# A change to a kernel

A Trainium2 kernel in Tile for eight cores. Each change is traced through the code before it is run; then its result is given, and at the end why.

## The inputs

From the reference program:

~~~python
kernel_name = 'mk_perceiver_d1_seqx_r4_394631'
~~~

The reference program's inputs, by name, type and shape, before any split over the cores:

~~~text
x: bfloat16 [128, 32, 256]
ctx_768: bfloat16 [128, 257, 192]
L0_xattn_Wq: bfloat16 [256, 512]
L0_xattn_Wk: bfloat16 [192, 512]
L0_xattn_Wv: bfloat16 [192, 512]
L0_xattn_Wo: bfloat16 [512, 256]
L0_xattn_bo: bfloat16 [256]
L0_attn_ln_g: bfloat16 [256]
L0_attn_ln_b: bfloat16 [256]
L0_attn_Wx: bfloat16 [256, 256]
L0_attn_Ww: bfloat16 [256, 256]
L0_attn_bw: bfloat16 [256]
L0_attn_Wk: bfloat16 [256, 256]
L0_attn_Wv: bfloat16 [256, 256]
L0_attn_Wr: bfloat16 [256, 256]
L0_attn_Wo: bfloat16 [256, 256]
L0_ffn_U1: bfloat16 [256, 64]
L0_ffn_V1: bfloat16 [64, 1024]
L0_ffn_b1: bfloat16 [1024]
L0_ffn_U2: bfloat16 [1024, 64]
L0_ffn_V2: bfloat16 [64, 256]
L0_ffn_b2: bfloat16 [256]
~~~

## The kernel

This version passes the check below.

~~~python
import numpy as np
import ml_dtypes
import concourse.bass as bass
from concourse import mybir
BF = mybir.dt.bfloat16
F32 = mybir.dt.float32
U32 = mybir.dt.uint32
AF = mybir.ActivationFunctionType
OP = mybir.AluOpType
EPS = 1e-5
def input_shard_spec():
    s = ("core_a", "core_b", "hbm")
    return {"x": (s, None, None), "ctx_768": (s, None, None)}
def _consts():
    ident = np.eye(128)
    mr = np.zeros((128, 256))
    mk = np.zeros((128, 256))
    sel = np.zeros((128, 256))
    for b in range(4):
        o = 32 * b
        for i in range(16):
            t = 16 + i
            c = b * 16 + i
            mr[o + 16:o + t + 1, c] = -1
            sel[o + t, c] = -1
            mk[o + i + 1:o + 16, c] = -1
        for k in range(2):
            m = 8 + 16 * k
            for i in range(8):
                c = 64 + b * 16 + k * 8 + i
                mr[o + m:o + m + i + 1, c] = -1
                sel[o + m + i, c] = -1
                s = m - 8 + i
                mk[o + s + 1:o + m, c] = -1
        for t in range(32):
            m = (t // 8) * 8 + 4
            c = 128 + b * 32 + t
            sel[o + t, c] = -1
            if t >= m:
                mr[o + m:o + t + 1, c] = -1
                mk[o + m:o + t + 1, c] = 1
            else:
                mr[o + t + 1:o + m, c] = 1
                mk[o + t + 1:o + m, c] = -1
    big = np.concatenate([mr, mk, sel], axis=1)
    selz = np.zeros((128, 8, 64))
    maskl = np.zeros((128, 4, 32))
    maskv = np.zeros((128, 8))
    for h in range(8):
        selz[64, h] = 1
        for b in range(4):
            selz[96 + h * 4 + b, h] = 1
            maskl[96 + h * 4 + b, b] = 1
            for g in range(4):
                maskv[g * 32 + h * 4 + b, h] = 1
    maskk = np.zeros((128, 4, 8, 4))
    for t in range(4):
        for half in range(2):
            maskk[64 * half:64 * half + 64, t, 2 * t + half, :] = 1
    e0 = np.zeros((128, 128))
    e0[0] = 1
    allc = np.concatenate([ident, big, selz.reshape(128, 512), maskl.reshape(128, 128), maskv,
                           maskk.reshape(128, 128), e0], axis=1).astype(ml_dtypes.bfloat16)
    dm = np.zeros((128, 2, 32), np.float32)
    for b in range(4):
        for s in range(32):
            for t in range(s, (s // 8) * 8 + 8):
                dm[32 * b + s, :, t] = 1
    return allc, dm.reshape(128, 64)
def kernel(tc, ins, outs):
    nc = tc.nc
    out = outs[0]
    allc_np, dm_np = _consts()
    allc_d = nc.inline_tensor(allc_np, name="allc_tbl")
    dm_d = nc.inline_tensor(dm_np, name="dm_tbl")
    NCC = allc_np.shape[1]
    with tc.sbuf_pool(name="w", bufs=1) as wp, tc.sbuf_pool(name="a", bufs=2) as ap, \
            tc.psum_pool(name="ps", bufs=1) as pp:
        V, S, G, T = nc.vector, nc.scalar, nc.gpsimd, nc.tensor
        def W(shape, dt, name):
            return wp.tile(shape, dt, name=name)
        def MM(shape, dt, name, tag="ma"):
            return pp.tile(shape, dt, name=name, tag=tag, bufs=2)
        S.preload_act_table_set("natural_log_exp_and_others")
        x_sb = W([128, 4, 256], BF, "x_sb")
        nc.sync.dma_start(out=x_sb[:], in_=ins["x"][:, :, :].flatten_outer_dims().rearrange("(g p) d -> p g d", p=128))
        ident = W([128, 128], BF, "ident")
        nc.scalar.dma_start(out=ident[:], in_=allc_d[:, 0:128])
        wk = W([128, 2, 512], BF, "wk")
        wq = W([128, 2, 512], BF, "wq")
        nc.sync.dma_start(out=wq[:], in_=ins["L0_xattn_Wq"][:, :].rearrange("(k p) c -> p k c", p=128))
        nc.scalar.dma_start(out=wk[:, 0, :], in_=ins["L0_xattn_Wk"][0:128, :])
        nc.scalar.dma_start(out=wk[0:64, 1, :], in_=ins["L0_xattn_Wk"][128:192, :])
        ctx = W([128, 16, 2, 256], BF, "ctx")
        cd = ins["ctx_768"]
        q2 = W([128, 16, 8, 32], BF, "q2")
        cl = W([16, 256], BF, "cl")
        V.memset(cl[:, 192:256], 0.0)
        V.memset(wk[64:128, 1, :], 0.0)
        for b0 in range(0, 16, 4):
            V.memset(ctx[:, b0:b0 + 4, :, 192:256], 1.0)
        V.memset(q2[64:128, 0:4], 0.0)
        def load_ctx(g):
            n = 2 if g == 0 else 4
            for b in range(4 * g, 4 * g + 4, n):
                for j in range(2):
                    nc.sync.dma_start(out=ctx[:, b:b + n, j, 0:192],
                                      in_=cd[b:b + n, j:256:2, :].rearrange("b p d -> p b d"))
        load_ctx(0)
        nc.scalar.dma_start(out=cl[:, 0:192], in_=cd[:, 256, :])
        tb = W([128, 904], BF, "tb")
        nc.sync.dma_start(out=tb[:], in_=allc_d[:, 896:1800])
        klbd = W([128, 4, 4, 128], BF, "klbd")
        G.memset(klbd[:, :, :, 0:96], 0.0)
        wv1 = W([128, 512], BF, "wv1")
        nc.sync.dma_start(out=wv1[:], in_=ins["L0_xattn_Wv"][0:128, :])
        wv2 = W([128, 512], BF, "wv2")
        w2x = W([128, 4, 512], BF, "w2x")
        G.memset(wv2[64:128], 0.0)
        G.memset(w2x[64:96], 0.0)
        nc.sync.dma_start(out=wv2[0:64, :], in_=ins["L0_xattn_Wv"][128:192, :])
        nc.sync.dma_start(out=w2x[0:64], in_=ins["L0_xattn_Wv"][128:192, :].unsqueeze(1).to_broadcast([64, 4, 512]))
        wo = W([128, 4, 256], BF, "wo")
        nc.sync.dma_start(out=wo[:], in_=ins["L0_xattn_Wo"][:, :].rearrange("(t p) d -> p t d", p=128))
        bo = W([128, 256], BF, "bo")
        nc.sync.dma_start(out=bo[:], in_=ins["L0_xattn_bo"][:].partition_broadcast(128))
        load_ctx(1)
        ws = {}
        def load_ws(n):
            ws[n] = W([128, 2, 256], BF, "a" + n)
            nc.sync.dma_start(out=ws[n][:], in_=ins["L0_attn_" + n][:, :].rearrange("(k p) c -> p k c", p=128))
        for n in ("Wx", "Ww", "Wr"):
            load_ws(n)
        lng = W([128, 2], BF, "lng")
        lnb = W([128, 2], BF, "lnb")
        nc.sync.dma_start(out=lng[:], in_=ins["L0_attn_ln_g"][:].rearrange("(k p) -> p k", p=128))
        nc.sync.dma_start(out=lnb[:], in_=ins["L0_attn_ln_b"][:].rearrange("(k p) -> p k", p=128))
        bw = W([128, 256], BF, "bw")
        G.memset(bw[:], 0.0)
        nc.sync.dma_start(out=bw[0:1, :], in_=ins["L0_attn_bw"][:].unsqueeze(0))
        mm_ = W([128, 768], BF, "mm_")
        load_ws("Wk")
        load_ws("Wv")
        nc.sync.dma_start(out=mm_[:], in_=allc_d[:, 128:896])
        G.memset(q2[64:128, 4:16], 0.0)
        dm = W([128, 64], F32, "dm")
        nc.sync.dma_start(out=dm[:], in_=dm_d[:, :])
        load_ws("Wo")
        load_ctx(2)
        load_ctx(3)
        u1 = W([128, 2, 128], BF, "u1")
        v1 = W([65, 1024], BF, "v1")
        u2 = W([128, 8, 128], BF, "u2")
        v2 = W([65, 256], BF, "v2")
        PT = W([65, 4, 128], BF, "PT")
        QT = W([65, 4, 128], BF, "QT")
        def load_ffn():
            G.memset(u1[:], 0.0)
            G.memset(u2[:], 0.0)
            G.memset(PT[64:65], 1.0)
            G.memset(QT[64:65], 1.0)
            nc.gpsimd.dma_start(out=u1[:, :, 0:64], in_=ins["L0_ffn_U1"][:, :].rearrange("(k p) c -> p k c", p=128))
            nc.gpsimd.dma_start(out=v1[0:64, :], in_=ins["L0_ffn_V1"][:, :])
            nc.gpsimd.dma_start(out=v1[64:65, :], in_=ins["L0_ffn_b1"][:].unsqueeze(0))
            nc.gpsimd.dma_start(out=u2[:, :, 0:64], in_=ins["L0_ffn_U2"][:, :].rearrange("(k p) c -> p k c", p=128))
            nc.gpsimd.dma_start(out=v2[0:64, :], in_=ins["L0_ffn_V2"][:, :])
            nc.gpsimd.dma_start(out=v2[64:65, :], in_=ins["L0_ffn_b2"][:].unsqueeze(0))
        mrk = mm_[:, 0:512]
        msel = mm_[:, 512:768]
        selz = tb[:, 0:512].rearrange("p (h c) -> p h c", h=8)
        maskl = tb[:, 512:640]
        maskv = tb[:, 640:648]
        maskk = tb[:, 648:776].rearrange("p (t h b) -> p t h b", t=4, h=8)
        e0 = tb[:, 776:904]
        NB = 2
        K16 = [W([128, 2, 4, 32], BF, "K16_%d" % i) for i in range(NB)]
        K80 = [W([128, 2, 4, 32], BF, "K80_%d" % i) for i in range(NB)]
        K81 = [W([128, 2, 4, 32], BF, "K81_%d" % i) for i in range(NB)]
        Ac = [W([128, 2, 2, 32], BF, "Ac_%d" % i) for i in range(NB)]
        Abd = [W([128, 2, 2, 4, 32], BF, "Abd_%d" % i) for i in range(NB)]
        def rec_zero():
          for i in range(NB):
            for z in (K16[i], K80[i], K81[i], Ac[i], Abd[i]):
                G.memset(z[:], 0.0)
        def layernorm(src, dst, pre, fold2=False):
            st = ap.tile([128, 6], F32, name=pre + "st")
            V.bn_stats(out=st[:], in_=src)
            mv = ap.tile([128, 2], F32, name=pre + "mv")
            V.bn_aggr(out=mv[:], in_=st[:])
            lv = ap.tile([128, 1], F32, name=pre + "lv")
            vv = ap.tile([128, 1], F32, name=pre + "vv")
            if fold2:
                V.tensor_scalar(vv[:], mv[:, 1:2], 1.0 + EPS, EPS * EPS, OP.mult, OP.add)
            else:
                V.tensor_scalar(vv[:], mv[:, 1:2], EPS, None, OP.add)
            S.activation(lv[:], vv[:], AF.Ln)
            rs = ap.tile([128, 1], F32, name=pre + "rs")
            S.activation(rs[:], lv[:], AF.Exp, scale=-0.5)
            V.tensor_scalar(dst, src, mv[:, 0:1], rs[:], OP.subtract, OP.mult)
        qT = W([128, 4, 512], BF, "qT")
        q1 = W([128, 16, 8, 32], BF, "q1")
        wkT = W([128, 4, 256], BF, "wkT")
        def queries(g):
            xn = ap.tile([128, 256], BF, name="xn")
            layernorm(x_sb[:, g, :], xn[:], "l1")
            xnT_ps = MM([128, 2, 128], BF, "xnT_ps")
            for k in range(2):
                T.transpose(xnT_ps[:, k, :], xn[:, k * 128:(k + 1) * 128], ident[:])
            xnT = ap.tile([128, 2, 128], BF, name="xnT")
            V.tensor_copy(xnT[:], xnT_ps[:])
            if g == 0:
                wkT_ps = MM([128, 4, 2, 128], BF, "wkT_ps", tag="st")
                for t in range(4):
                    for k in range(2):
                        T.transpose(wkT_ps[:, t, k, :], wk[:, k, t * 128:(t + 1) * 128], ident[:])
                S.copy(wkT[:], wkT_ps[:].rearrange("p t k c -> p t (k c)"))
            q_ps = MM([128, 4, 128], F32, "q_ps")
            for t in range(4):
                for k in range(2):
                    T.matmul(q_ps[:, t, :], wq[:, k, t * 128:(t + 1) * 128], xnT[:, k, :], start=(k == 0), stop=(k == 1))
            qs = qT[:, :, g * 128:(g + 1) * 128]
            S.copy(qs, q_ps[:])
            for k in range(2):
                p1 = [MM([128, 4, 128], F32, "qp%d" % half) for half in range(2)]
                for t in range(4):
                    for half in range(2):
                        r = slice(64 * half, 64 * half + 64)
                        T.matmul(p1[half][:, t, :], wkT[r, t, k * 128:(k + 1) * 128], qs[r, t, :], start=True, stop=True)
                for half in range(2):
                    n = 128 if k == 0 else 64
                    o = (q1 if k == 0 else q2)[0:n, 4 * g:4 * g + 4, half:8:2, :].rearrange("p b t s -> p t b s")
                    i_ = p1[half][0:n].rearrange("p t (b s) -> p t b s", b=4)
                    (V.tensor_copy if half == 0 else S.copy)(o, i_)
        queries(0)
        clT_ps = MM([128, 2, 16], BF, "clT_ps", tag="mr")
        for k in range(2):
            T.transpose(clT_ps[:, k, :], cl[:, k * 128:(k + 1) * 128], ident[0:16, 0:16])
        clT = W([128, 2, 16], BF, "clT")
        V.tensor_copy(clT[:], clT_ps[:])
        clTx = W([128, 2, 4, 8, 4], BF, "clTx")
        for k in range(2):
            V.tensor_copy(clTx[:, k], clT[:, k].rearrange("p (g b) -> p g b", g=4).unsqueeze(2).to_broadcast([128, 4, 8, 4]))
        kl_ps = MM([128, 4, 16], F32, "kl_ps", tag="mr")
        for t in range(4):
            for k in range(2):
                T.matmul(kl_ps[:, t, :], wk[:, k, t * 128:(t + 1) * 128], clT[:, k, :], start=(k == 0), stop=(k == 1))
        kl = W([128, 4, 16], BF, "kl")
        V.tensor_copy(kl[:], kl_ps[:])
        for g in range(4):
            V.tensor_tensor(klbd[:, g, :, 96:128].rearrange("p t (h b) -> p t h b", h=8),
                            kl[:, :, 4 * g:4 * g + 4].unsqueeze(2).to_broadcast([128, 4, 8, 4]),
                            maskk, OP.mult)
        vl_ps = MM([128, 512], F32, "vl_ps", tag="mr")
        T.matmul(vl_ps[:], clTx[:, 0].rearrange("p g h b -> p (g h b)"), wv1[:], start=True, stop=False)
        T.matmul(vl_ps[:], clTx[:, 1].rearrange("p g h b -> p (g h b)"), wv2[:], start=False, stop=True)
        vl = W([128, 512], BF, "vl")
        V.tensor_tensor(vl[:].rearrange("p (h c) -> p h c", h=8), vl_ps[:].rearrange("p (h c) -> p h c", h=8),
                        maskv.unsqueeze(2).to_broadcast([128, 8, 64]), OP.mult)
        for g in range(4):
            nc.sync.dma_start(out=w2x[96:128, g, :], in_=vl[32 * g:32 * g + 32, :])
        lngf = W([128, 2], F32, "lngf")
        lnbf = W([128, 2], F32, "lnbf")
        wzr = W([128, 2, 512], BF, "wzr")
        xb = W([128, 4, 256], F32, "xb")
        def weights():
            G.tensor_copy(lngf[:], lng[:])
            G.tensor_copy(lnbf[:], lnb[:])
            wxT_ps = MM([128, 2, 2, 128], BF, "wxT_ps", tag="mr")
            for k in range(2):
                for m in range(2):
                    T.transpose(wxT_ps[:, m, k, :], ws["Wx"][:, k, m * 128:(m + 1) * 128], ident[:])
            wxT = W([128, 2, 256], BF, "wxT")
            V.tensor_copy(wxT[:], wxT_ps[:].rearrange("p m k c -> p m (k c)"))
            wxw_ps = MM([128, 2, 256], F32, "wxw_ps", tag="mr")
            for k in range(2):
                for m in range(2):
                    T.matmul(wxw_ps[:, k, :], wxT[:, m, k * 128:(k + 1) * 128], ws["Ww"][:, m, :], start=(m == 0), stop=(m == 1))
            V.tensor_copy(wzr[:, :, 0:256], wxw_ps[:])
            G.tensor_scalar(wzr[:, :, 256:512], ws["Wr"][:], -1.0, None, OP.mult)
        every = W([128, 8, 1024], BF, "every")
        osb = W([128, 4, 256], BF, "osb")
        def attention(g, hook=None):
            G.tensor_tensor(xb[:, g, :], x_sb[:, g, :], bo[:], OP.add)
            U1 = ap.tile([128, 8, 128], BF, name="U1")
            U2 = ap.tile([128, 8, 128], BF, name="U2")
            sl = MM([128, 128], F32, "sl")
            for t in range(4):
                T.matmul(sl[:], klbd[:, g, t, :], qT[:, t, g * 128:(g + 1) * 128], start=(t == 0), stop=(t == 3))
            pl = ap.tile([128, 128], BF, name="pl")
            S.activation(pl[96:128], sl[96:128], AF.Exp, scale=0.125)
            plm = ap.tile([128, 128], BF, name="plm")
            G.tensor_tensor(plm[96:128], pl[96:128], maskl[96:128], OP.mult)
            G.tensor_copy(U2[96:128], plm[96:128].unsqueeze(1).to_broadcast([32, 8, 128]))
            for b in range(4):
                bb = 4 * g + b
                if b % 2 == 0:
                    ct_ps = pp.tile([128, 2, 2, 256], BF, name="ct_ps", tag="ct", bufs=1)
                    ctT2 = ap.tile([128, 2, 2, 256], BF, name="ctT2", bufs=3)
                    for b2 in range(2):
                        for j in range(2):
                            for k in range(2):
                                T.transpose(ct_ps[:, b2, k, j * 128:(j + 1) * 128],
                                            ctx[:, bb + b2, j, k * 128:(k + 1) * 128], ident[:])
                    V.tensor_copy(ctT2[:], ct_ps[:])
                ctT = ctT2[:, b % 2]
                st = pp.tile([128, 2, 256], F32, name="st", tag="st", bufs=2)
                for j in range(2):
                    for k in range(2):
                        T.matmul(st[:, j, :], ctT[:, k, j * 128:(j + 1) * 128],
                                 (q1 if k == 0 else q2)[:, bb].rearrange("p h s -> p (h s)"),
                                 start=(k == 0), stop=(k == 1))
                pT = ap.tile([128, 2, 256], BF, name="pT", bufs=3)
                S.activation(pT[:], st[:], AF.Exp, scale=0.125)
                u = pp.tile([128, 2, 256], F32, name="u", tag="u", bufs=1)
                for j in range(2):
                    T.matmul(u[:, 0, :], ctx[:, bb, j, 0:128], pT[:, j, :], start=(j == 0), stop=(j == 1))
                for j in range(2):
                    T.matmul(u[0:96, 1, :], ctx[:, bb, j, 128:224], pT[:, j, :], start=(j == 0), stop=(j == 1))
                V.tensor_copy(U1[:, :, b * 32:(b + 1) * 32], u[:, 0, :].rearrange("p (h s) -> p h s", h=8))
                S.copy(U2[0:96, :, b * 32:(b + 1) * 32], u[0:96, 1, :].rearrange("p (h s) -> p h s", h=8))
                if b == 0 and hook is not None:
                    hook()
            o_ps = MM([128, 4, 128], F32, "o_ps")
            z_ps = MM([128, 4, 128], F32, "z_ps")
            for t in range(4):
                for half in range(2):
                    h = 2 * t + half
                    T.matmul(z_ps[64 * half:64 * half + 64, t, :], selz[:, h, :], U2[:, h, :], start=True, stop=True)
            for t in range(4):
                for half in range(2):
                    h = 2 * t + half
                    o = o_ps[64 * half:64 * half + 64, t, :]
                    T.matmul(o, wv1[:, h * 64:(h + 1) * 64], U1[:, h, :], start=True, stop=False)
                    T.matmul(o, w2x[:, g, h * 64:(h + 1) * 64], U2[:, h, :], start=False, stop=True)
            rz = ap.tile([128, 4, 128], F32, name="rz")
            lz = ap.tile([128, 4, 128], F32, name="lz")
            S.activation(lz[:], z_ps[:], AF.Ln)
            S.activation(rz[:], lz[:], AF.Exp, scale=-1.0)
            oT = ap.tile([128, 4, 128], BF, name="oT")
            V.tensor_tensor(oT[:], o_ps[:], rz[:], OP.mult)
            y_ps = MM([128, 256], F32, "y_ps")
            for t in range(4):
                T.matmul(y_ps[:], oT[:, t, :], wo[:, t, :], start=(t == 0), stop=(t == 3))
            x1 = ap.tile([128, 256], F32, name="x1", bufs=4)
            V.tensor_tensor(x1[:], y_ps[:], xb[:, g, :], OP.add)
            return x1
        def recurrence(g, x1):
            i = g % NB
            xn2 = ap.tile([128, 256], BF, name="xn2")
            layernorm(x1[:], xn2[:], "l2", fold2=True)
            t_ps = MM([128, 2, 128], BF, "t_ps", tag="mr")
            for k in range(2):
                T.transpose(t_ps[:, k, :], xn2[:, k * 128:(k + 1) * 128], ident[:])
            xT = ap.tile([128, 2, 128], BF, name="xT")
            for k in range(2):
                V.tensor_scalar(xT[:, k, :], t_ps[:, k, :], lngf[:, k:k + 1], lnbf[:, k:k + 1], OP.mult, OP.add)
            zr_ps = MM([128, 512], F32, "zr_ps", tag="mr")
            for k in range(2):
                T.matmul(zr_ps[:], xT[:, k, :], wzr[:, k, :], start=(k == 0), stop=False)
            T.matmul(zr_ps[:, 0:256], e0, bw[:], start=False, stop=True)
            ee = ap.tile([128, 512], F32, name="ee")
            S.activation(ee[:], zr_ps[:], AF.Exp)
            V.tensor_scalar(ee[:], ee[:], 4.8e8, None, OP.min)
            ll = ap.tile([128, 512], BF, name="ll")
            S.activation(ll[:], ee[:], AF.Ln, bias=1.0)
            kv_ps = MM([128, 512], F32, "kv_ps", tag="mr")
            for c in range(2):
                for k in range(2):
                    T.matmul(kv_ps[:, c * 128:(c + 1) * 128], ws["Wk"][:, k, c * 128:(c + 1) * 128], xT[:, k, :],
                             start=(k == 0), stop=(k == 1))
            for k in range(2):
                T.matmul(kv_ps[:, 256:512], xT[:, k, :], ws["Wv"][:, k, :], start=(k == 0), stop=(k == 1))
            kv = ap.tile([128, 512], BF, name="kv")
            S.copy(kv[:], kv_ps[:])
            v = kv[:, 256:512]
            RE = ap.tile([128, 2, 512], BF, name="RE")
            for c in range(2):
                ex = MM([128, 512], F32, "ex", tag="mr")
                T.matmul(ex[:], ll[:, c * 128:(c + 1) * 128], mrk, start=True, stop=False)
                T.matmul(ex[:, 0:256], ll[:, 256 + c * 128:256 + (c + 1) * 128], msel, start=False, stop=True)
                S.activation(RE[:, c, :], ex[:], AF.Exp)
            R = RE[:, :, 0:256]
            kk = kv[:, 0:256].rearrange("p (c b s) -> p c b s", c=2, b=4)
            Kd = ap.tile([128, 2, 4, 32], BF, name="Kd")
            e8 = RE[:, :, 320:384].rearrange("p c (b k s) -> p c b k s", b=4, k=2)
            V.tensor_tensor(K16[i][:, :, :, 0:16], kk[:, :, :, 0:16],
                            RE[:, :, 256:320].rearrange("p c (b s) -> p c b s", b=4), OP.mult)
            V.tensor_tensor(K80[i][:, :, :, 0:8], kk[:, :, :, 0:8], e8[:, :, :, 0, :], OP.mult)
            V.tensor_tensor(K81[i][:, :, :, 16:24], kk[:, :, :, 16:24], e8[:, :, :, 1, :], OP.mult)
            V.tensor_tensor(Kd[:], kk, RE[:, :, 384:512].rearrange("p c (b s) -> p c b s", b=4), OP.mult)
            At = [MM([128, 2, 2, 32], F32, "At%d" % half, tag="mr") for half in range(2)]
            for b in range(4):
                for c in range(2):
                    for half in range(2):
                        r = slice(64 * half, 64 * half + 64)
                        od = At[half][32 * b:32 * b + 32, 0, c, :]
                        dd = At[half][32 * b:32 * b + 32, 1, c, :]
                        T.matmul(od[:, 16:32], K16[i][r, c, b, :], R[r, c, b * 16:b * 16 + 16], start=True, stop=False,
                                 tile_position=(64 * half, 32 * b), skip_group_check=True)
                        T.matmul(od[:, 24:32], K81[i][r, c, b, :], R[r, c, 64 + b * 16 + 8:64 + b * 16 + 16], start=False,
                                 stop=True, tile_position=(64 * half, 32 * b), skip_group_check=True)
                        T.matmul(od[:, 8:16], K80[i][r, c, b, :], R[r, c, 64 + b * 16:64 + b * 16 + 8], start=True, stop=True,
                                 tile_position=(64 * half, 32 * b), skip_group_check=True)
                        T.matmul(dd, Kd[r, c, b, :], R[r, c, 128 + b * 32:128 + b * 32 + 32], start=True, stop=True,
                                 tile_position=(64 * half, 32 * b), skip_group_check=True)
            for half in range(2):
                V.tensor_copy(Ac[i][:, half, :, 8:32], At[half][:, 0, :, 8:32])
                V.copy_predicated(Ac[i][:, half], dm[:].bitcast(U32).rearrange("p (c t) -> p c t", c=2), At[half][:, 1])
            for b in range(4):
                q = slice(32 * b, 32 * b + 32)
                V.tensor_copy(Abd[i][q, :, :, b, :], Ac[i][q])
            g_ps = MM([128, 2, 128], F32, "g_ps", tag="mr")
            for c in range(2):
                for half in range(2):
                    h = 2 * c + half
                    T.matmul(g_ps[64 * half:64 * half + 64, c, :], v[:, h * 64:(h + 1) * 64],
                             Abd[i][:, half, c].rearrange("p b t -> p (b t)"), start=True, stop=True)
            gT = ap.tile([128, 2, 128], BF, name="gT")
            S.copy(gT[:], g_ps[:])
            y_ps = MM([128, 256], F32, "y2_ps", tag="mr")
            for c in range(2):
                T.matmul(y_ps[:], gT[:, c, :], ws["Wo"][:, c, :], start=(c == 0), stop=(c == 1))
            x2 = ap.tile([128, 256], F32, name="x2", bufs=4)
            V.tensor_tensor(x2[:], y_ps[:], x1[:], OP.add)
            xn3 = ap.tile([128, 256], BF, name="xn3", bufs=4)
            layernorm(x2[:], xn3[:], "l3")
            return x2, xn3
        def rmsT(g, xn3, x3T):
            t_ps = MM([128, 2, 128], BF, "t3_ps", tag="mr")
            for k in range(2):
                T.transpose(t_ps[:, k, :], xn3[:, k * 128:(k + 1) * 128], ident[:])
            V.tensor_copy(x3T[:, :, g * 128:(g + 1) * 128], t_ps[:])
        def ffn(mid, x3T):
            p_ps = MM([128, 512], F32, "p_ps", tag="mr")
            for k in range(2):
                T.matmul(p_ps[:], u1[:, k, :], x3T[:, k, :], start=(k == 0), stop=(k == 1))
            PTf = PT[:].rearrange("p g t -> p (g t)")
            V.tensor_copy(PTf[0:64, :], p_ps[0:64, :])
            q_ps = MM([128, 512], F32, "fq_ps", tag="mr")
            for f in range(8):
                h_ps = MM([128, 512], F32, "h_ps", tag="st" if f % 2 else "ma")
                T.matmul(h_ps[:], v1[:, f * 128:(f + 1) * 128], PTf, start=True, stop=True)
                H = ap.tile([128, 512], BF, name="H", bufs=3)
                S.activation(H[:], h_ps[:], AF.Gelu_apprx_tanh)
                T.matmul(q_ps[:], u2[:, f, :], H[:], start=(f == 0), stop=(f == 7))
            V.tensor_copy(QT[0:64].rearrange("p g t -> p (g t)"), q_ps[0:64, :])
            for g in range(4):
                y_ps = MM([128, 256], F32, "y3_ps", tag="mr" if g % 2 else "ma")
                T.matmul(y_ps[:], QT[:, g, :], v2[:], start=True, stop=True)
                V.tensor_tensor(osb[:, g, :], y_ps[:], mid[g][0][:], OP.add)
        mid = []
        x3T = W([128, 2, 512], BF, "x3T")
        for g in range(4):
            def hook(g=g):
                if g == 0:
                    rec_zero()
                    weights()
                if g == 1:
                    load_ffn()
                if g < 3:
                    queries(g + 1)
            x1 = attention(g, hook)
            mid.append(recurrence(g, x1))
            rmsT(g, mid[g][1], x3T)
        ffn(mid, x3T)
        with tc.collective(replica_groups=[list(range(8))], shared_outs=[every[:]], sems=1) as cc:
            (recv,) = cc.sems
            inc = cc.remote_dma_broadcast_einops(every[:], osb[:].rearrange("p g d -> p (g d)"), remote_sem=recv,
                                                 repeat="R p f -> S p R f")
            cc.wait_inc(recv, inc, acquire=[every[:]])
        for g in range(4):
            (nc.sync if g % 2 else nc.scalar).dma_start(
                out=out[:, :, :].flatten_outer_dims().rearrange("(r g p) f -> p g r f", r=8, g=4)[:, g],
                in_=every[:, :, g * 256:(g + 1) * 256])
~~~

## The check

Each version is built for the chip and then run in the instruction-level simulator with its race detector on. The run must end, and the outputs must be finite and agree with the reference within bounds. A version can fail by a data race, a semaphore race, a deadlock, NaN or inf, wrong values, a read of memory that it has not written, or a refusal by the build. The simulator fills memory that was never written with NaN and refuses most reads of bytes that still belong to an earlier tile. Tile gives a tile its slot at its first write; tiles of one tag take their slots in the order in which the code first writes them, while other ready work may be reordered; a deadlock over slots is found when the kernel is built.

## Change 1, to the kernel above

~~~diff
--- before.py
+++ after.py
@@ -2,6 +2,7 @@
 import ml_dtypes
 import concourse.bass as bass
 from concourse import mybir
+from concourse.libnrt import PhysicalAddress, get_dma_mask_from_physical, logical_to_physical_core_id
 BF = mybir.dt.bfloat16
 F32 = mybir.dt.float32
 U32 = mybir.dt.uint32
@@ -182,20 +183,27 @@
           for i in range(NB):
             for z in (K16[i], K80[i], K81[i], Ac[i], Abd[i]):
                 G.memset(z[:], 0.0)
-        def layernorm(src, dst, pre, fold2=False):
+        mhalf = W([128, 1], F32, "mhalf")
+        G.memset(mhalf[:], -0.5)
+        def layernorm(src, dst, pre, fold2=False, pool=False):
             st = ap.tile([128, 6], F32, name=pre + "st")
             V.bn_stats(out=st[:], in_=src)
             mv = ap.tile([128, 2], F32, name=pre + "mv")
             V.bn_aggr(out=mv[:], in_=st[:])
-            lv = ap.tile([128, 1], F32, name=pre + "lv")
-            vv = ap.tile([128, 1], F32, name=pre + "vv")
-            if fold2:
-                V.tensor_scalar(vv[:], mv[:, 1:2], 1.0 + EPS, EPS * EPS, OP.mult, OP.add)
+            rs = ap.tile([128, 1], F32, name=pre + "rs")
+            if pool:
+                ve = ap.tile([128, 1], F32, name=pre + "ve")
+                V.tensor_scalar(ve[:], mv[:, 1:2], EPS, None, OP.add)
+                G.tensor_tensor(rs[:], ve[:], mhalf[:], OP.pow)
             else:
-                V.tensor_scalar(vv[:], mv[:, 1:2], EPS, None, OP.add)
-            S.activation(lv[:], vv[:], AF.Ln)
-            rs = ap.tile([128, 1], F32, name=pre + "rs")
-            S.activation(rs[:], lv[:], AF.Exp, scale=-0.5)
+                lv = ap.tile([128, 1], F32, name=pre + "lv")
+                vv = ap.tile([128, 1], F32, name=pre + "vv")
+                if fold2:
+                    V.tensor_scalar(vv[:], mv[:, 1:2], 1.0 + EPS, EPS * EPS, OP.mult, OP.add)
+                else:
+                    V.tensor_scalar(vv[:], mv[:, 1:2], EPS, None, OP.add)
+                S.activation(lv[:], vv[:], AF.Ln)
+                S.activation(rs[:], lv[:], AF.Exp, scale=-0.5)
             V.tensor_scalar(dst, src, mv[:, 0:1], rs[:], OP.subtract, OP.mult)
         qT = W([128, 4, 512], BF, "qT")
         q1 = W([128, 16, 8, 32], BF, "q1")
@@ -277,7 +285,6 @@
                     T.matmul(wxw_ps[:, k, :], wxT[:, m, k * 128:(k + 1) * 128], ws["Ww"][:, m, :], start=(m == 0), stop=(m == 1))
             V.tensor_copy(wzr[:, :, 0:256], wxw_ps[:])
             G.tensor_scalar(wzr[:, :, 256:512], ws["Wr"][:], -1.0, None, OP.mult)
-        every = W([128, 8, 1024], BF, "every")
         osb = W([128, 4, 256], BF, "osb")
         def attention(g, hook=None):
             G.tensor_tensor(xb[:, g, :], x_sb[:, g, :], bo[:], OP.add)
@@ -344,17 +351,18 @@
             x1 = ap.tile([128, 256], F32, name="x1", bufs=4)
             V.tensor_tensor(x1[:], y_ps[:], xb[:, g, :], OP.add)
             return x1
-        def recurrence(g, x1):
+        def recurrence(g, x1, hook=None):
             i = g % NB
+            tag = "mr" if g < 3 else "ma"
             xn2 = ap.tile([128, 256], BF, name="xn2")
             layernorm(x1[:], xn2[:], "l2", fold2=True)
-            t_ps = MM([128, 2, 128], BF, "t_ps", tag="mr")
+            t_ps = MM([128, 2, 128], BF, "t_ps", tag=tag)
             for k in range(2):
                 T.transpose(t_ps[:, k, :], xn2[:, k * 128:(k + 1) * 128], ident[:])
             xT = ap.tile([128, 2, 128], BF, name="xT")
             for k in range(2):
                 V.tensor_scalar(xT[:, k, :], t_ps[:, k, :], lngf[:, k:k + 1], lnbf[:, k:k + 1], OP.mult, OP.add)
-            zr_ps = MM([128, 512], F32, "zr_ps", tag="mr")
+            zr_ps = MM([128, 512], F32, "zr_ps", tag=tag)
             for k in range(2):
                 T.matmul(zr_ps[:], xT[:, k, :], wzr[:, k, :], start=(k == 0), stop=False)
             T.matmul(zr_ps[:, 0:256], e0, bw[:], start=False, stop=True)
@@ -363,7 +371,7 @@
             V.tensor_scalar(ee[:], ee[:], 4.8e8, None, OP.min)
             ll = ap.tile([128, 512], BF, name="ll")
             S.activation(ll[:], ee[:], AF.Ln, bias=1.0)
-            kv_ps = MM([128, 512], F32, "kv_ps", tag="mr")
+            kv_ps = MM([128, 512], F32, "kv_ps", tag=tag)
             for c in range(2):
                 for k in range(2):
                     T.matmul(kv_ps[:, c * 128:(c + 1) * 128], ws["Wk"][:, k, c * 128:(c + 1) * 128], xT[:, k, :],
@@ -375,10 +383,13 @@
             v = kv[:, 256:512]
             RE = ap.tile([128, 2, 512], BF, name="RE")
             for c in range(2):
-                ex = MM([128, 512], F32, "ex", tag="mr")
+                ex = MM([128, 512], F32, "ex", tag=tag)
                 T.matmul(ex[:], ll[:, c * 128:(c + 1) * 128], mrk, start=True, stop=False)
                 T.matmul(ex[:, 0:256], ll[:, 256 + c * 128:256 + (c + 1) * 128], msel, start=False, stop=True)
-                S.activation(RE[:, c, :], ex[:], AF.Exp)
+                last = S.activation(RE[:, c, :], ex[:], AF.Exp)
+            if hook is not None:
+                with tc.issue_after(last.ins):
+                    hook()
             R = RE[:, :, 0:256]
             kk = kv[:, 0:256].rearrange("p (c b s) -> p c b s", c=2, b=4)
             Kd = ap.tile([128, 2, 4, 32], BF, name="Kd")
@@ -388,7 +399,7 @@
             V.tensor_tensor(K80[i][:, :, :, 0:8], kk[:, :, :, 0:8], e8[:, :, :, 0, :], OP.mult)
             V.tensor_tensor(K81[i][:, :, :, 16:24], kk[:, :, :, 16:24], e8[:, :, :, 1, :], OP.mult)
             V.tensor_tensor(Kd[:], kk, RE[:, :, 384:512].rearrange("p c (b s) -> p c b s", b=4), OP.mult)
-            At = [MM([128, 2, 2, 32], F32, "At%d" % half, tag="mr") for half in range(2)]
+            At = [MM([128, 2, 2, 32], F32, "At%d" % half, tag=tag) for half in range(2)]
             for b in range(4):
                 for c in range(2):
                     for half in range(2):
@@ -409,43 +420,47 @@
             for b in range(4):
                 q = slice(32 * b, 32 * b + 32)
                 V.tensor_copy(Abd[i][q, :, :, b, :], Ac[i][q])
-            g_ps = MM([128, 2, 128], F32, "g_ps", tag="mr")
+            g_ps = MM([128, 2, 128], F32, "g_ps", tag=tag)
             for c in range(2):
                 for half in range(2):
                     h = 2 * c + half
                     T.matmul(g_ps[64 * half:64 * half + 64, c, :], v[:, h * 64:(h + 1) * 64],
                              Abd[i][:, half, c].rearrange("p b t -> p (b t)"), start=True, stop=True)
             gT = ap.tile([128, 2, 128], BF, name="gT")
-            S.copy(gT[:], g_ps[:])
-            y_ps = MM([128, 256], F32, "y2_ps", tag="mr")
+            (V.tensor_copy if g == 3 else S.copy)(gT[:], g_ps[:])
+            y_ps = MM([128, 256], F32, "y2_ps", tag=tag)
             for c in range(2):
                 T.matmul(y_ps[:], gT[:, c, :], ws["Wo"][:, c, :], start=(c == 0), stop=(c == 1))
             x2 = ap.tile([128, 256], F32, name="x2", bufs=4)
             V.tensor_tensor(x2[:], y_ps[:], x1[:], OP.add)
             xn3 = ap.tile([128, 256], BF, name="xn3", bufs=4)
-            layernorm(x2[:], xn3[:], "l3")
+            layernorm(x2[:], xn3[:], "l3", pool=(g == 3))
             return x2, xn3
         def rmsT(g, xn3, x3T):
-            t_ps = MM([128, 2, 128], BF, "t3_ps", tag="mr")
+            t_ps = MM([128, 2, 128], BF, "t3_ps", tag="mr" if g < 3 else "ma")
             for k in range(2):
                 T.transpose(t_ps[:, k, :], xn3[:, k * 128:(k + 1) * 128], ident[:])
             V.tensor_copy(x3T[:, :, g * 128:(g + 1) * 128], t_ps[:])
-        def ffn(mid, x3T):
-            p_ps = MM([128, 512], F32, "p_ps", tag="mr")
-            for k in range(2):
-                T.matmul(p_ps[:], u1[:, k, :], x3T[:, k, :], start=(k == 0), stop=(k == 1))
-            PTf = PT[:].rearrange("p g t -> p (g t)")
-            V.tensor_copy(PTf[0:64, :], p_ps[0:64, :])
-            q_ps = MM([128, 512], F32, "fq_ps", tag="mr")
-            for f in range(8):
-                h_ps = MM([128, 512], F32, "h_ps", tag="st" if f % 2 else "ma")
-                T.matmul(h_ps[:], v1[:, f * 128:(f + 1) * 128], PTf, start=True, stop=True)
-                H = ap.tile([128, 512], BF, name="H", bufs=3)
+        def ffn(g0, n, mid, x3T):
+            N = 128 * n
+            F = 4 // n if n < 4 else 1
+            p_ps = pp.tile([128, 512], F32, name="p_ps", tag="u", bufs=1)
+            for k in range(2):
+                T.matmul(p_ps[:, 0:N], u1[:, k, :], x3T[:, k, g0 * 128:g0 * 128 + N], start=(k == 0), stop=(k == 1))
+            PTf = PT[:, g0:g0 + n].rearrange("p g t -> p (g t)")
+            V.tensor_copy(PTf[0:64, :], p_ps[0:64, 0:N])
+            q_ps = pp.tile([128, 512], F32, name="fq_ps", tag="ct", bufs=1)
+            for f0 in range(0, 8, F):
+                h_ps = MM([128, F, N], F32, "h_ps", tag="st")
+                H = ap.tile([128, F, N], BF, name="H%d" % n, bufs=3)
+                for f in range(F):
+                    T.matmul(h_ps[:, f, :], v1[:, (f0 + f) * 128:(f0 + f + 1) * 128], PTf, start=True, stop=True)
                 S.activation(H[:], h_ps[:], AF.Gelu_apprx_tanh)
-                T.matmul(q_ps[:], u2[:, f, :], H[:], start=(f == 0), stop=(f == 7))
-            V.tensor_copy(QT[0:64].rearrange("p g t -> p (g t)"), q_ps[0:64, :])
-            for g in range(4):
-                y_ps = MM([128, 256], F32, "y3_ps", tag="mr" if g % 2 else "ma")
+                for f in range(F):
+                    T.matmul(q_ps[:, 0:N], u2[:, f0 + f, :], H[:, f, :], start=(f0 + f == 0), stop=(f0 + f == 7))
+            V.tensor_copy(QT[0:64, g0:g0 + n].rearrange("p g t -> p (g t)"), q_ps[0:64, 0:N])
+            for g in range(g0, g0 + n):
+                y_ps = MM([128, 256], F32, "y3_ps", tag="mr")
                 T.matmul(y_ps[:], QT[:, g, :], v2[:], start=True, stop=True)
                 V.tensor_tensor(osb[:, g, :], y_ps[:], mid[g][0][:], OP.add)
         mid = []
@@ -460,15 +475,27 @@
                 if g < 3:
                     queries(g + 1)
             x1 = attention(g, hook)
-            mid.append(recurrence(g, x1))
+            mid.append(recurrence(g, x1, (lambda: ffn(0, 3, mid, x3T)) if g == 3 else None))
             rmsT(g, mid[g][1], x3T)
-        ffn(mid, x3T)
-        with tc.collective(replica_groups=[list(range(8))], shared_outs=[every[:]], sems=1) as cc:
-            (recv,) = cc.sems
-            inc = cc.remote_dma_broadcast_einops(every[:], osb[:].rearrange("p g d -> p (g d)"), remote_sem=recv,
-                                                 repeat="R p f -> S p R f")
-            cc.wait_inc(recv, inc, acquire=[every[:]])
-        for g in range(4):
-            (nc.sync if g % 2 else nc.scalar).dma_start(
-                out=out[:, :, :].flatten_outer_dims().rearrange("(r g p) f -> p g r f", r=8, g=4)[:, g],
-                in_=every[:, :, g * 256:(g + 1) * 256])
+        ffn(3, 1, mid, x3T)
+        every = W([128, 7, 1024], BF, "every")
+        od = out[:, :, :].flatten_outer_dims().rearrange("(r g p) f -> p g r f", r=8, g=4)
+        with tc.collective(replica_groups=[list(range(8))], shared_outs=[every[:]], sems=4) as cc:
+            for arm in tc.SwitchCoreId([mybir.EngineType.Pool, mybir.EngineType.SP], n=128):
+                rank = arm.logical % 8
+                base = arm.logical - rank
+                phys = logical_to_physical_core_id(base)
+                if rank:
+                    pa = PhysicalAddress.from_phys(phys)
+                    for g in range(4):
+                        cc.remote_dma(every[:, rank - 1, g * 256:(g + 1) * 256], osb[:, g, :], remote_sem=cc.sems[g],
+                                      pid=pa.pnc, routing_id=pa.rid,
+                                      dma_engine_mask=get_dma_mask_from_physical(arm.pa.phys, phys))
+                else:
+                    cc.wait_entry_barrier(synchronizes=[every[:]])
+                    for g in range(4):
+                        inc = sum(bin(get_dma_mask_from_physical(logical_to_physical_core_id(base + r), phys)).count("1")
+                                  for r in range(1, 8))
+                        cc.wait_inc(cc.sems[g], inc, acquire=[every[:, :, g * 256:(g + 1) * 256]])
+                        nc.sync.dma_start(out=od[:, g, 0], in_=osb[:, g, :])
+                        nc.sync.dma_start(out=od[:, g, 1:8], in_=every[:, :, g * 256:(g + 1) * 256])
~~~

### Trace

1. The diff in order.
 - Import: three core-id and DMA-mask helpers.
 - `layernorm`: `mhalf` [128,1] is filled by GpSimd. A `pool` branch adds tile `ve` and one GpSimd `pow`; `rs` is allocated earlier.
 - `every` moves to the end and becomes [128,7,1024].
 - `recurrence`: tag "ma" for g=3, a `hook` after the two `ex` exponentials under `tc.issue_after(last.ins)`, and VectorE for `gT` when g=3.
 - `rmsT`: tag "ma" for g=3.
 - `ffn(g0, n, ...)`: tags "u", "ct", "st", "mr"; F blocks per `h_ps`; run as (0,3) inside recurrence 3 and as (3,1) at the end.
 - The broadcast becomes a gather to rank 0 with four semaphores. Only rank 0 writes `out`.

2. `G.tensor_tensor(rs[:], ve[:], mhalf[:], OP.pow)`: is each operand written and reachable? `G.memset(mhalf[:], -0.5)` writes all 128 partitions, and `V.tensor_scalar(ve...)` writes the other input. All three are SBUF fp32, so the ban on GpSimd touching PSUM is not met. `ve` is variance + 1e-5, hence positive, and a power of -0.5 gives the same number as `Ln` then `Exp` with scale -0.5. The Trainium skill does not say whether GpSimd takes `pow`; that stays as residual doubt. In the `else` branch `lv`, `vv`, `rs` are written and read as before. The `V.tensor_scalar(dst...)` that reads `rs` is another engine's instruction, and the tile dependency orders it.

3. PSUM: does the new tagging still fit eight banks? "ma" 2, "st" 2, "mr" 2, "ct" 1, "u" 1 make 8. `p_ps` and `fq_ps` are [128,512] F32, 2048 bytes. `h_ps` for n=3 has F = 4//3 = 1, N = 384: 1536 bytes. For n=1 it has F = 4, N = 128: 4·128·4 = 2048 bytes. Each is one bank, so no new bank is asked for.

4. Can slot order lock the build? Tag "ma" in the last round: attention 3 writes `sl`, `z_ps`, `o_ps`, `y_ps`. Recurrence 3 then writes `t_ps`, `zr_ps`, `kv_ps`, `ex`, `ex`, `At0`, `At1`, `g_ps`, `y2_ps`, and then `t3_ps`. Only the `At` pair must coexist, and two slots hold it. `g_ps` needs `At0` released by `V.copy_predicated`, which needs nothing from later "ma" tiles.
 The hook's ffn uses none of "ma". Its `fq_ps` takes "ct" after the last `ct_ps` was copied by `V.tensor_copy(ctT2[:], ct_ps[:])`; its `p_ps` takes "u" after the b=3 copies out of `u`. `h_ps` alternates the two "st" slots, each freed by its Gelu. `y3_ps` takes "mr" after `rmsT(2)`. In `ffn(3,1)` `p_ps` waits for the first ffn's copy, and `fq_ps` for its `QT` copy. Neither of those depends on the second call, so no cycle forms.

5. Does `issue_after` close a cycle? It makes the hook's ScalarE instructions, eight Gelus, follow the second `Exp` into `RE`. That `Exp` depends on `ll`, `mrk`, `msel` and "ma" slots, none of which comes from ffn(0,3). The edge points backward in program order and stays acyclic. Recurrence 3 has no later ScalarE work: `gT` is on VectorE and the third layernorm uses GpSimd.

6. ffn(0,3) data: `mid` holds entries 0, 1, 2 when the lambda runs, because entry 3 is appended only after `recurrence` returns. The loop `range(0, 3)` reads exactly those, from `x2` with bufs=4. `x3T[:, k, 0:384]` was filled by `rmsT(0..2)`. `PTf` is [65, 384]: rows 0:64 come from `p_ps[0:64, 0:384]`, and row 64 from `G.memset(PT[64:65], 1.0)` traced in round 1. The f0 loop goes 0..7 with start at 0 and stop at 7.
 ffn(3,1): f0 is 0 and 4. Matmuls write `h_ps[:, 0..3, :]`, all 512 columns, before the Gelu reads them. `u2` index f0+f runs 0..7, start at 0, stop at 7. `PT[:, 3:4]` and `QT[0:64, 3:4]` touch nothing read by the first call.

7. Accumulation bits: do four `start=True` matmuls in one `h_ps` bank harm one another? Each is a complete group; the Trainium skill's PSUM page says the start clears bits, not data, so earlier columns stay. The accumulating `fq_ps` lives alone in the "ct" bank, and interleaved `h_ps` starts land in "st" banks. Its partial sum survives.

8. Space: `every` shrinks by 2048 bytes. `H3` is 3·768 = 2304 bytes, and `H1` is 3·1024, equal to the old `H`. Growth is a few hundred bytes with `mhalf` and `ve`; the large tiles sum well below 208 KiB.

9. Gather indices: rank 1 writes `every[:, 0, ...]`, rank 4 `every[:, 3, ...]`, rank 7 `every[:, 6, ...]`; all are disjoint. For g=0 columns 0:256, g=3 columns 768:1024. Rank 0 sends `osb[:, g, :]` to `od[:, g, 0]` and `every[:, :, g*256:(g+1)*256]`, [128,7,256], to `od[:, g, 1:8]`. Row r takes slot r-1, which matches the sender. `osb[:, 3]` comes from ffn(3,1), traced ahead of the collective.

10. Semaphores: could a wait be met early? Each g has its own semaphore, and seven senders raise it. The sender's mask is `get_dma_mask_from_physical(arm.pa.phys, phys)`; the receiver sums the bit counts of the same function over r = 1..7 with the same destination. The wait therefore needs every engine of every sender, and no increment of another g can substitute. The DMA page of the Trainium skill warns that intermediate counts prove nothing; here the wait is for the full total. That total assumes one increment per mask bit, which the printed lines do not show.

11. Entry: may a sender write before rank 0 is ready? `cc.wait_entry_barrier(synchronizes=[every[:]])` stands only in rank 0's arm; the senders' wait would sit inside `remote_dma`, whose body is left out. `every` owns a bufs=1 slot and no compute instruction writes it, so no earlier local access can collide. The switch covers Pool and SP, and the printed output DMAs go through `nc.sync`, which is SP.

12. Only rank 0 writes `out`; whether the other cores' copies are compared is not printed. Row coverage on rank 0 is complete: 8 ranks by 4 groups by 128 rows.

13. Weighing: the tags, slots, PSUM groups and indices all close. The riskiest new access is the remote write into `every`, closed by `cc.wait_inc(cc.sems[g], inc, acquire=[...])` with the sum over seven masks. Doubt remains over the GpSimd `pow`, the entry barrier and the outputs of ranks 1 to 7. The forecast is that the version passes.

Verdict before the run: it passes the check (chance of passing: 70 in 100).

### Result

The version passed the check.

## Why change 1 passed

A near version read memory that it had not written, or went out of bounds:

~~~text
concourse.bass_interp.WorkerFailure: Worker process crashed during simulation: 2 (exit code 1), 6 (exit code 1)
Worker 2 raised RuntimeError: Attempt to read data for sbuf tensor every_1695 (id: 235) accessed memory that's uninitialized
(The other workers' errors are in this exception's `raised`, and on stderr.)
~~~

From that version to this one:

~~~diff
--- before.py
+++ after.py
@@ -480,6 +480,7 @@
         ffn(3, 1, mid, x3T)
         every = W([128, 7, 1024], BF, "every")
+        od = out[:, :, :].flatten_outer_dims().rearrange("(r g p) f -> p g r f", r=8, g=4)
         with tc.collective(replica_groups=[list(range(8))], shared_outs=[every[:]], sems=4) as cc:
-            for arm in tc.SwitchCoreId([mybir.EngineType.Pool], n=128):
+            for arm in tc.SwitchCoreId([mybir.EngineType.Pool, mybir.EngineType.SP], n=128):
                 rank = arm.logical % 8
                 base = arm.logical - rank
@@ -497,6 +498,4 @@
                                   for r in range(1, 8))
                         cc.wait_inc(cc.sems[g], inc, acquire=[every[:, :, g * 256:(g + 1) * 256]])
-        od = out[:, :, :].flatten_outer_dims().rearrange("(r g p) f -> p g r f", r=8, g=4)
-        for g in range(4):
-            nc.scalar.dma_start(out=od[:, g, 0], in_=osb[:, g, :])
-            nc.sync.dma_start(out=od[:, g, 1:8], in_=every[:, :, g * 256:(g + 1) * 256])
+                        nc.sync.dma_start(out=od[:, g, 0], in_=osb[:, g, :])
+                        nc.sync.dma_start(out=od[:, g, 1:8], in_=every[:, :, g * 256:(g + 1) * 256])
~~~

The likeliest break was the read of `every`. On ranks 1 to 7 nobody writes that core's own `every`: each sender's `cc.remote_dma(every[:, rank - 1, ...], ...)` is aimed at the `pid` and `routing_id` of `base`, so bytes land on rank 0 alone.

What keeps it right is that both output DMAs stand in the `else:` arm, which only rank 0 runs, and `tc.SwitchCoreId([mybir.EngineType.Pool, mybir.EngineType.SP], n=128)` takes SP, the engine of `nc.sync`, into the branch. There `cc.wait_inc(cc.sems[g], inc, acquire=[every[:, :, g * 256:(g + 1) * 256]])` executes nothing itself; it makes the later read of that slice wait for seven senders' counts, and ranks 1 to 7 fill slots 0 to 6.

The near version switched Pool only and read `every` after the join, on all cores. Worker 2 stopped with "sbuf tensor every_1695 ... accessed memory that's uninitialized", as a rank that only sends must; worker 6 crashed too, but its message is not printed. The rule, that memory must be written on the core that reads it, comes from the checker and the message. That `out` is needed from rank 0 alone is shown only by the pass.

The trace in hindsight. The forecast was right. Step 9's slot map shows that rank 0's read is covered; steps 10 and 11 came near but never asked whether ranks 1 to 7 read their unwritten `every`, the fault of the near version. Step 12 has the fact, "Only rank 0 writes `out`", without that use.

Step 5's "Recurrence 3 has no later ScalarE work" holds: `layernorm(x1[:], xn2[:], "l2", ...)` precedes the hook, and the two Gelus of `ffn(3, 1, ...)` come after `recurrence` has returned.

Steps 10 to 12 rested on left-out lines: one increment per mask bit, the senders' entry wait, the comparison of other cores' outputs. The pass settles these and `pow` for the checker, not for the chip.

To carry over. When a broadcast to all cores becomes a gather to one, check that every read of the receive buffer sits in the receiving core's arm and that the engine issuing it is in the switch's list.
